# A change to a kernel

A Trainium2 kernel in raw Bass. Each change is traced through the code before it is run; then its result is given, and at the end why.

## The inputs

From the reference program:

~~~python
kernel_name = 'mk_conv_preact_d4_conv_nchw8_r4_adc212'
~~~

The reference program's inputs, by name, type and shape:

~~~text
x: float32 [2, 8, 256, 256]
L0_conv_w1: float32 [8, 256, 1024]
L0_conv_b1: float32 [8, 1024]
L0_conv_w2: float32 [8, 1024, 256]
L0_conv_b2: float32 [8, 256]
L1_conv_weight: float32 [8, 8, 3, 3]
L1_conv_bias: float32 [8]
L2_conv_w1: float32 [8, 256, 1024]
L2_conv_b1: float32 [8, 1024]
L2_conv_w2: float32 [8, 1024, 256]
L2_conv_b2: float32 [8, 256]
L3_conv_w1: float32 [8, 256, 1024]
L3_conv_b1: float32 [8, 1024]
L3_conv_w2: float32 [8, 1024, 256]
L3_conv_b2: float32 [8, 256]
~~~

## The kernel

This version passes the check below. Parts that the changes do not touch are left out, as marked.

~~~python
from contextlib import ExitStack
import concourse.bass as bass
import concourse.mybir as mybir
F32 = mybir.dt.float32
F32R = mybir.dt.float32r
ALU = mybir.AluOpType
ACT = mybir.ActivationFunctionType
AX = mybir.AxisListType
B, C, N, D, H = 2, 8, 256, 256, 1024
PART = 128
DC = D // PART
NC = N // PART
TOK = B * N
HT = H // PART
NPAIR = C // 2
LAYERS = 3
EXPERTS = LAYERS * C
BCOLS = C * HT + C * DC
GN_EPS = 1e-5
RING = 4
GROUPS = 2
SPAN = PART // GROUPS
SQUARE = 32
# ... lines 24 to 34 left out
BOTH = tuple(range(B))
HALVED = (C - 1, C)
PASSES = [(E, bs) for E in range(EXPERTS) for bs in (((0,), (1,)) if E in HALVED else (BOTH,))]
UNITS = HT * len(PASSES)
FINAL = len(PASSES) - 1
def pass_of(E, b):
    return next(p for p, (e, bs) in enumerate(PASSES) if e == E and b in bs)
def first_pass(E):
    return pass_of(E, 0)
def last_pass(E):
    return pass_of(E, B - 1)
def unit(p, t):
    return HT * p + t
# ... lines 48 to 51 left out
SPLITS = [(p, b) for p, (E, bs) in enumerate(PASSES) for b in bs]
def split_no(p, b):
    return SPLITS.index((p, b))
def evicted_by(p):
    return DC * (p + 1)
PA, PB, PC, PD = (pass_of(E, b) for E in HALVED for b in range(B))
def split_steps():
    at = {}
    for p, b in SPLITS[2:]:
        if p == PD:
            at[unit(PC, 6)] = (p, b)
        elif p != PC:
            at[unit(p - 1, (5 if p == 2 else 2) + 2 * b)] = (p, b)
    return at
# ... lines 66 to 68 left out
def split_by(E, k):
    return 8 * E + [chunk(E, i) for i in range(8)].index(k) + 1
def weight_steps():
    at = {0: [(0, 2)], 1: [(0, 3), (0, 4)], 2: [(0, 5), (0, 6)], 3: [(0, 7)]}
    for E in range(1, EXPERTS):
        p = first_pass(E) - 1
        steps = [unit(p, t) for t in range(HT)]
        if E == 1:
            steps = [3, 4, 4, 5, 5, 6, 7, 7]
        elif E == C:
            steps = [unit(q, t) for q in (PA, PB) for t in (1, 3, 5, 7)]
        elif E == C + 1:
            steps = [unit(PC, 7)] + [unit(PD, t) for t in range(1, 8)]
        for k, u in enumerate(steps):
            at.setdefault(u, []).append((E, k))
    return at
SPLIT_AT = split_steps()
WEIGHTS_AT = weight_steps()
TURNS = (11, 13, 14, 15, 25, 27, 29, 31)
# ... lines 88 to 135 stand in the diff
    parts = []
    while d < end:
        n = min(end, (d // SPAN + 1) * SPAN) - d
        parts.append((j, n, d // PART, d % PART // SPAN, d % SPAN))
        d, j = d + n, j + n
    return parts
PIECES_BACK = sum(len(rows_back(k)) for k in range(NBLK))
def blocks(q):
    b, i = divmod(q, TILES)
    return b, slice(2 * i, min(2 * i + 2, NBLK))
def tile_width(q):
    b, own = blocks(q)
    return own.stop - own.start
def build(nc, x, w1, b1, w2, b2, cw, cb, out):
    x1_dram = nc.dram_tensor("x1_scratch", (C, DP, TOK), F32, kind="Internal").ap()
    with ExitStack() as ctx:
        def sb(name, shape, dt=F32, where=ctx):
            return where.enter_context(nc.sbuf_tensor(name, shape, dt))
        def bank(name):
            return ctx.enter_context(nc.psum_tensor(name, [PART, 512], F32))
        def sem(name):
            return ctx.enter_context(nc.semaphore(name))
# ... lines 158 to 162 left out
        XT = sb("XT", [PART, DC, C, B, N])
        W1raw = sb("W1raw", [PART, DC, H])
        W2raw = sb("W2raw", [PART, HT, D])
        W1h = sb("W1h", [PART, 2, DC, H], F32R)
        W1l = sb("W1l", [PART, 2, DC, H], F32R)
        W2h = sb("W2h", [PART, 2, HT, D], F32R)
        W2l = sb("W2l", [PART, 2, HT, D], F32R)
        XN = sb("XN", [PART, DC, B, N])
        Xh = sb("Xh", [PART, 2, DC, B, N], F32R)
# ... lines 172 to 192 stand in the diff
        member = sb("member", [PART, NPAIR, 2, ROWS])
        group = sb("group", [PART, NPAIR])
        of_group = sb("of_group", [PART, NPAIR, 2])
        conv_bias = sb("conv_bias", [PART, C])
        conv_mean = sb("conv_mean", [PART, 1])
        conv_abs = sb("conv_abs", [PART, C * KS * KS])
        conv_sum = sb("conv_sum", [PART, 1])
# ... lines 200 to 207 left out
        with ExitStack() as use:
            NAT = sb("NAT", [PART, NPAIR, B, 2, NC, D], F32, use)
        with ExitStack() as use:
            XFIN = sb("XFIN", [PART, 2, DC, B, N], F32, use)
            OUTT = sb("OUTT", [PART, B, NC * D], F32, use)
        XC = sb("XC", [PART, B, NBLK, NP])
# ... lines 214 to 217 left out
        ACC = [[bank(f"ACC_{i}_{m}") for m in range(DC)] for i in range(2)]
        STAT = bank("STAT")
        TR = bank("TR")
        ROT = [ACC[1][0], ACC[1][1], ACC[0][0], ACC[0][1]]
        x_first = [sem(f"x_first{i}") for i in range(2 * B)]
        x_in = [sem(f"x_in{g}") for g in range(1, NPAIR)]
        w1_first = [sem(f"w1_first{hh}") for hh in range(2)]
        w2_first = [sem(f"w2_first{hh}") for hh in range(2)]
        w1_in, w2_in, bias_in, conv_in = sem("w1_in"), sem("w2_in"), sem("bias_in"), sem("conv_in")
        consts, diag_zero = sem("consts"), sem("diag_zero")
        in_turned = sem("in_turned")
# ... lines 229 to 236 stand in the diff
                                                 sem("g2_done"))
        evicted = sem("evicted")
        prep = sem("prep")
        x1_out, xc_in = sem("x1_out"), sem("xc_in")
        x1_last = [sem(f"x1_last{b}") for b in range(B)]
        xc_last = [sem(f"xc_last{b}") for b in range(B)]
        cst_done, pads = sem("cst_done"), sem("pads")
        cn_done, chi, clo, conv_mm, cadded = (sem("cn_done"), sem("chi"), sem("clo"), sem("conv_mm"), sem("cadded"))
        mean_fixed = sem("mean_fixed")
        x2_in = [sem(f"x2_in{b}") for b in range(B)]
        out_evac = sem("out_evac")
        final_in, final_done, final_dve = sem("final_in"), sem("final_done"), sem("final_dve")
        out_st = [sem(f"out_st{b}") for b in range(B)]
        block = ctx.enter_context(nc.Block())
# ... lines 251 to 256 stand in the diff
            return (ACC[PC % 2] + [TR])[q % BANKS]
        def w1_loaded(E):
            return 16 * min(E, C - 1) + 16 * GROUPS * max(E + 1 - C, 0)
        def w2_columns(w, E):
            return w.rearrange("p t (c g i) -> p (t c) g i", c=DC, g=GROUPS)
        def w2_stored(w, E):
            if E < C or E == EXPERTS - 1:
# ... lines 264 to 271 left out
        def same_slot(p):
            E, bs = PASSES[p]
            return [pass_of(E - 2, b) for b in bs] if E >= 2 else []
        @block.sync
        def _(sp):
# ... lines 277 to 280 left out
            def load_squares(g, e):
                for b in range(B):
                    for k in range(NSQ):
                        own = x[b, 2 * g + e, 0, SQUARE * k:SQUARE * (k + 1)]
                        runs = bass.AP(tensor=own.tensor, offset=own.offset,
# ... lines 286 to 288 left out
            def load_biases():
                for f in range(LAYERS):
# ... lines 291 to 293 left out
            def load_w1(E):
                f, e = divmod(E, C)
                wait(sp, wlo, split_by(E - 1, 3) if E else 0)
# ... lines 297 to 302 left out
            def load_w2(E):
                f, e = divmod(E, C)
                wait(sp, wlo, 8 * E)
# ... lines 306 to 326 left out
            def load_conv():
# ... lines 328 to 332 left out
                sp.dma_start(conv_bias[:], cb.unsqueeze(0).broadcast_to([PART, C])).then_inc(conv_in, 16)
            def store_x1(e, bs, done):
                sp.wait_ge(evicted, evicted_by(pass_of(e, bs[-1])))
                cols = slice(bs[0] * N, (bs[-1] + 1) * N)
                rows = x1_dram[e, :, cols].rearrange("r (b n) -> r b n", n=N)
                for i, b in enumerate(bs):
                    sp.dma_start(rows[1:D + 1, i].rearrange("(c p) n -> p c n", p=PART), XT[:, :, e, b]
                                 ).then_inc(done, 16)
                    sp.dma_start(rows[D + 1:DP, i], XT[PART - 1:PART, DC - 1, e, b].unsqueeze(1)
                                 .broadcast_to([1, DP - D - 1, N])).then_inc(done, 16)
                sp.dma_start(rows[0:1], XT[0:1, 0, e, bs[0]:bs[-1] + 1]).then_inc(done, 16)
# ... lines 344 to 352 left out
            def give_back(q):
                b, own = blocks(q)
                sp.wait_ge(cadded, q + 1)
                for j, n, c, g, i in rows_back(own.start):
                    sp.dma_start(XT[GROUPS * i + g:GROUPS * (i + n):GROUPS, c, :, b],
                                 XC[j * C:(j + n) * C, b, own.start, 1:N + 1]).then_inc(x2_in[b], 16)
            for E in range(3, C + 1):
                store_x1(E - 3, BOTH, x1_out)
                load_w1(E)
                for e in READ_BACK.get(E, ()):
                    load_xc(e, BOTH, x1_out, 80 * (E - 2), xc_in)
# ... lines 364 to 369 left out
            store_x1(C - 2, BOTH, x1_out)
            load_xc(C - 2, BOTH, x1_out, 80 * (C - 1), xc_in)
# ... lines 372 to 384 left out
            def store_out(e, b, n):
# ... lines 386 to 394 left out
                for k in range(NSQ):
                    own = out[b, e, 0, run * k:run * (k + 1)]
                    runs = bass.AP(tensor=own.tensor, offset=own.offset,
# ... lines 398 to 413 left out
        def _(pool):
            nc.gpsimd.memset(ident[:], 0.0).then_inc(diag_zero, 1)
            nc.gpsimd.memset(ones_mean[:], 1.0 / PART).then_inc(consts, 1)
            nc.gpsimd.memset(half[:], -0.5).then_inc(consts, 1)
# ... lines 418 to 421 left out
                                    pattern=[[-1, PART]], channel_multiplier=1).then_inc(consts, 1)
            pool.wait_ge(diag_zero, 3)
            for kw in range(KS):
                nc.gpsimd.affine_select(out=diag[:, kw], in_=diag[:, kw], compare_op=ALU.not_equal, fill=1.0,
                                        base=C * (1 - kw), pattern=[[-1, C], [-C, ROWS]], channel_multiplier=1
                                        ).then_inc(consts, 1)
            nc.gpsimd.affine_select(out=member[:], in_=member[:], compare_op=ALU.not_equal, fill=1.0, base=0,
# ... lines 429 to 438 stand in the diff
                nc.gpsimd.tensor_copy(XC[:, b, :, 0:1], XC[:, b, :, 1:2]).then_inc(pads, 1)
                nc.gpsimd.tensor_copy(XC[:, b, :, NP - 1:NP], XC[:, b, :, N:N + 1]).then_inc(pads, 1)
                pool.wait_ge(pads, 2 + 2 * b)
            def normalise_tile(q):
                b, own = blocks(q)
                if q == 0:
                    pool.wait_ge(prep, 5 + KS + KS * (KS + 2))
                wait(pool, conv_mm, q - CRING + 1)
                nc.gpsimd.tensor_scalar(CN[:, q % CRING, 0:tile_width(q)], XC[:, b, own], CST[:, b:b + 1],
                                        CST[:, B + b:B + b + 1], ALU.mult, ALU.add).then_inc(cn_done, 1)
            for J in range(NJOBS):
                rstd(J)
                if J == 0:
                    pool.wait_ge(bias_in, 16 * 2 * LAYERS)
                    nc.gpsimd.tensor_copy(bias2_apart[:].rearrange("r (i g) -> r g i", g=GROUPS),
                                          bias2_rows[:].rearrange("r (g i) -> r g i", g=GROUPS)).then_inc(bias_moved, 1)
# ... lines 455 to 461 stand in the diff
        def _(act):
            def x_evac(i):
                e, b = divmod(i, B)
                act.wait_ge(in_tr, i + 1)
                if i < 4:
                    act.wait_ge(bn_done, i + 1)
                src = bank_of(i)
                nc.scalar.activation(XT[:, :, e, b], src[:].rearrange("p (c n) -> p c n", c=DC), ACT.Copy
                                     ).then_inc(in_evac_act, 1)
            def w_hi(E, k):
                par, free = E % 2, HT * (last_pass(E - 2) + 1) if E >= 2 else 0
                k = chunk(E, k)
                if k < 4:
                    hh, c = divmod(k, DC)
# ... lines 476 to 479 left out
                    wait(act, g1_done, free)
                    at = slice(hh * 512, hh * 512 + 512)
                    dst, src = W1h[:, par, c, at], W1raw[:, c, at]
                else:
# ... lines 484 to 487 left out
                    wait(act, g2_done, free)
                    at = slice(2 * (k - 4), 2 * (k - 4) + 2)
                    dst, src = w2_stored(W2h[:, par, at], E), w2_columns(W2raw[:, at], E)
                nc.scalar.activation(dst, src, ACT.Copy).then_inc(whi, 1)
            def x_hi(p, b):
                E = PASSES[p][0]
                par = E % 2
                act.wait_ge(xn_done, split_no(p, b) + 1)
                if E >= 2:
                    act.wait_ge(g1_done, HT * (pass_of(E - 2, b) + 1))
                nc.scalar.activation(Xh[:, par, :, b], XN[:, :, b], ACT.Copy).then_inc(xhi, 1)
            def gelu(u):
                p, t = divmod(u, HT)
                E, n = PASSES[p][0], width(p)
                f, e = divmod(E, C)
                act.wait_ge(g1_done, u + 1)
                wait(act, hlo, u - 1)
                act_of_layer = ACT.Gelu if f == LAYERS - 1 else ACT.Gelu_apprx_tanh
                col = HT * e + t
                nc.scalar.activation(HR[:, u % 2, 0:n], G1[u % 2][:, 0:n], act_of_layer,
                                     bias=BT1[:, f, col:col + 1]).then_inc(gelu_done, 1)
                act.wait_ge(gelu_done, u + 1)
                wait(act, g2_done, u - RING + 1)
                nc.scalar.activation(Hh[:, u % RING, 0:n], HR[:, u % 2, 0:n], ACT.Copy
                                     ).then_inc(hhi, 1)
            def conv_high(q):
                b, own = blocks(q)
                w = tile_width(q)
                if q == 0:
# ... lines 517 to 523 stand in the diff
            def give_back(q):
                b, own = blocks(q)
                if own.stop - own.start < 2:
                    return
                act.wait_ge(cadded, q + 1)
                for j, n, c, g, i in rows_back(own.stop - 1):
                    nc.scalar.dma_start(XT[GROUPS * i + g:GROUPS * (i + n):GROUPS, c, :, b],
                                        XC[j * C:(j + n) * C, b, own.stop - 1, 1:N + 1]).then_inc(x2_in[b], 16)
            for e in range(2):
# ... lines 533 to 539 stand in the diff
                w_hi(0, k)
            for b in range(B):
                x_hi(0, b)
            act.wait_ge(bias_tr, LAYERS + 2)
            nc.scalar.activation(BT1[:], TR[:, 0:LAYERS * C * HT].rearrange("p (f c) -> p f c", f=LAYERS), ACT.Copy
                                 ).then_inc(bias1_t, 1)
# ... lines 546 to 548 left out
            for u in range(UNITS):
                p, t = divmod(u, HT)
                E = PASSES[p][0]
                if u == unit(PC, 0):
                    for q in range(B * TILES):
# ... lines 554 to 556 left out
                        if q == FIRST["round"]:
                            x_hi(PC, 0)
# ... lines 559 to 561 left out
                for weight in WEIGHTS_AT.get(u, ()):
# ... lines 563 to 570 left out
        def _(dve):
            def x_evac(i):
                e, b = divmod(i, B)
                dve.wait_ge(in_tr, i + 1)
                nc.vector.tensor_copy(XT[:, :, e, b], bank_of(i)[:].rearrange("p (c n) -> p c n", c=DC)
                                      ).then_inc(in_evac_dve, 1)
            def turn_in(g, i):
                e, b = divmod(i, B)
                if i == 0:
                    dve.wait_ge(x_in[g - 1], 16 * 2 * B * NSQ)
                src = NAT[:, g, b, e].rearrange("p c d -> p (c d)").rearrange("p (s c r) -> p c s r", c=DC, r=SQUARE)
# ... lines 582 to 589 stand in the diff
                            dve.wait_ge(in_turned, 2 * e - 4)
                        if of == 0:
                            dve.wait_ge(evicted, evicted_by(pass_of(e + i, b)))
                        elif of == 0.5:
# ... lines 594 to 637 stand in the diff
                k = chunk(E, k)
                if k < 4:
                    hh, c = divmod(k, DC)
                    at = slice(hh * 512, hh * 512 + 512)
                    dst, src, high = W1l[:, par, c, at], W1raw[:, c, at], W1h[:, par, c, at]
                else:
                    at = slice(2 * (k - 4), 2 * (k - 4) + 2)
                    dst, high = w2_stored(W2l[:, par, at], E), w2_stored(W2h[:, par, at], E)
                    src = w2_columns(W2raw[:, at], E)
                nc.vector.tensor_tensor(dst, src, high.bitcast(F32), ALU.subtract).then_inc(wlo, 1)
# ... lines 648 to 656 stand in the diff
                nc.vector.tensor_tensor(Xl[:, par, :, b], XN[:, :, b],
                                        Xh[:, par, :, b].bitcast(F32), ALU.subtract).then_inc(xlo, 1)
            def h_lo(u):
                n = width(u // HT)
                dve.wait_ge(hhi, u + 1)
                nc.vector.tensor_tensor(Hl[:, u % RING, 0:n], HR[:, u % 2, 0:n],
                                        Hh[:, u % RING, 0:n].bitcast(F32), ALU.subtract).then_inc(hlo, 1)
            def evict(p, bs=None):
                E, bs = PASSES[p][0], bs or PASSES[p][1]
                f, e = divmod(E, C)
                dve.wait_ge(g2_done, HT * (p + 1))
                own = slice(bs[0], bs[-1] + 1)
                cols = slice(0, width(p)) if len(bs) == len(PASSES[p][1]) else slice(bs[0] * N, (bs[-1] + 1) * N)
                for m in range(DC):
                    at = XT[:, m, e, own]
                    dst = XFIN[:, E % 2, m, own] if f == LAYERS - 1 else at
                    nc.vector.scalar_tensor_tensor(dst, acc(p, m)[:, cols].rearrange("p (b n) -> p b n", n=N),
                                                   BT2[:, f, e, m:m + 1], at, ALU.add, ALU.add).then_inc(evicted, 1)
            def turn_out(E, b):
                n = E - 2 * C
                dve.wait_ge(evicted, evicted_by(len(PASSES) - EXPERTS + E))
                wait(dve, out_st[b], stored(n))
                for c in range(DC):
                    dst = OUTT[:, b].rearrange("p (s c g o) -> p c s o g", c=DC, g=GROUPS, o=SQUARE // GROUPS)[:, c]
                    ins = nc.vector.transpose(dst, XFIN[:, E % 2, c, b].rearrange("p (i s) -> p s i", i=SQUARE))
                ins.then_inc(out_evac, 1)
            def add_final_bias():
                e = C - 1
                for m in range(DC):
# ... lines 686 to 700 stand in the diff
                nc.vector.tensor_scalar(conv_neg[:], conv_rep[:], 0.0, None, ALU.is_lt).then_inc(prep, 1)
                nc.vector.scalar_tensor_tensor(conv_abs[:], conv_out[:], -1.0, conv_out[:], ALU.mult, ALU.max,
                                               accum_out=conv_sum[:]).then_inc(prep, 1)
                for kw in range(KS):
                    nc.vector.tensor_reduce(mask[:, kw], diag[:, kw].rearrange("p c j -> p j c"), AX.X, ALU.add
                                            ).then_inc(prep, 1)
                nc.vector.tensor_reduce(group[:], member[:].rearrange("p g i j -> p g (i j)"), AX.X, ALU.add
                                        ).then_inc(prep, 1)
                dve.wait_ge(prep, 3 + KS)
                nc.vector.scalar_tensor_tensor(conv_sign[:], conv_rep[:], 0.0, conv_neg[:], ALU.is_gt, ALU.subtract
                                               ).then_inc(prep, 1)
                nc.vector.tensor_scalar(conv_mean[:], conv_sum[:], 1.0 / (C * KS * KS), None, ALU.mult
                                        ).then_inc(prep, 1)
            def bias_of_next():
                at = BT2[:, 1]
                nc.vector.tensor_tensor(at, at, conv_bias[:].unsqueeze(2).broadcast_to([PART, C, DC]), ALU.add)
            def band(kh):
# ... lines 718 to 720 left out
                for kw in range(KS):
                    nc.vector.tensor_tensor(band_tap[:, kw],
                                            sign[:, kh, kw:kw + 1].broadcast_to([PART, ROWS, C]),
                                            mask[:, kw].unsqueeze(2).broadcast_to([PART, ROWS, C]), ALU.mult
                                            ).then_inc(prep, 1)
                dve.wait_ge(prep, before + KS)
                nc.vector.tensor_tensor(band_sum[:], band_tap[:, 0], band_tap[:, 1], ALU.add).then_inc(prep, 1)
                dve.wait_ge(prep, before + KS + 1)
                nc.vector.tensor_tensor(BAND[:, kh], band_sum[:], band_tap[:, 2], ALU.add).then_inc(prep, 1)
            def conv_low(q):
# ... lines 731 to 733 left out
                nc.vector.tensor_tensor(Cl[:, q % CRING, 0:w], CN[:, q % CRING, 0:w],
                                        Ch[:, q % HRING, 0:w].bitcast(F32), ALU.subtract).then_inc(clo, 1)
            def conv_add(q):
                b, own = blocks(q)
                w = tile_width(q)
                dve.wait_ge(conv_mm, q + 1)
                at = XC[:, b, own, 1:N + 1]
                nc.vector.scalar_tensor_tensor(at, conv_bank(q)[:, 0:w * N].rearrange("p (k n) -> p k n", k=w),
                                               conv_mean[:, 0:1], at, ALU.mult, ALU.add).then_inc(cadded, 1)
            def beside_tile(q):
# ... lines 744 to 750 stand in the diff
                    deviate(LAST_JOB)
# ... lines 752 to 761 stand in the diff
                    deviate(FIRST_JOB)
# ... lines 763 to 769 stand in the diff
            for i in range(4):
# ... lines 771 to 786 stand in the diff
                x_evac(i)
            dve.wait_ge(bias1_t, 1)
            n = C * DC
            for f in range(LAYERS):
                at = LAYERS * C * HT + (f if f == 0 else LAYERS + f) * n
                nc.vector.tensor_copy(BT2[:, f], TR[:, at:at + n].rearrange("p (e m) -> p e m", e=C)).then_inc(bias2_t, 1)
            dve.wait_ge(bias2_t, LAYERS)
            for u in range(UNITS):
# ... lines 795 to 801 stand in the diff
                    for q in range(B * TILES):
                        if q + 1 < B * TILES:
                            conv_low(q + 1)
                        conv_add(q)
# ... lines 806 to 835 stand in the diff
                if u + 1 in SPLIT_AT:
                    norm(*SPLIT_AT[u + 1])
                if u in SPLIT_AT:
                    x_lo(*SPLIT_AT[u])
                if u == unit(FINAL - 1, 6):
                    add_final_bias()
                if E > 2 * C and t in (3, 5):
                    turn_out(E - 1, (t - 3) // 2)
                if u in TURNS:
                    turn_in(*divmod(TURNS.index(u) + 4 * B, 2 * B))
# ... lines 846 to 855 left out
        def _(pe):
            def x_transpose(i):
                e, b = divmod(i, B)
# ... lines 859 to 865 left out
                for c in range(DC):
                    for r in range(NC):
                        at = c * N + r * PART
                        ins = nc.tensor.transpose(dst[:, at:at + PART],
                                                  NAT[:, e // 2, b, e % 2, r, c * PART:(c + 1) * PART], ident[:])
                ins.then_inc(in_tr, 1)
            def stay_busy(n):
# ... lines 873 to 888 stand in the diff
                par, n = E % 2, width(p)
                wait(pe, gelu_done, u - 1)
                col = slice(t * PART, (t + 1) * PART)
                parts = [(w, xx, c) for c in range(DC) for w, xx in ((W1l, Xh), (W1h, Xl), (W1h, Xh))]
                if t == 0:
                    parts = [(w, Xh, c) for c in range(DC) for w in (W1l, W1h)] + [(W1h, Xl, c) for c in range(DC)]
# ... lines 895 to 898 left out
                for i, (w, xx, c) in enumerate(parts):
# ... lines 900 to 902 left out
                    ins = nc.tensor.matmul(G1[u % 2][:, 0:n], w[:, par, c, col], rhs,
                                           start=i == 0, stop=i == len(parts) - 1)
                ins.then_inc(g1_done, 1)
            def g2(u):
                p, t = divmod(u, HT)
# ... lines 908 to 911 left out
                if t == 0:
                    wait(pe, evicted, evicted_by(p - 2))
# ... lines 914 to 916 left out
                    if p == PC:
                        pe.wait_ge(cadded, B * TILES)
                high, low = Hh[:, u % RING, 0:n], Hl[:, u % RING, 0:n]
                for m in range(DC):
                    col = slice(m * PART, (m + 1) * PART)
# ... lines 922 to 924 left out
                for m in range(DC):
                    col = slice(m * PART, (m + 1) * PART)
                    ins = nc.tensor.matmul(acc(p, m), W2h[:, par, t, col], low, start=False, stop=t == HT - 1)
                ins.then_inc(g2_done, 1)
            def final_residual(b):
# ... lines 930 to 932 left out
                for r in range(NC):
                    for c in range(DC):
                        at = r * D + c * PART
                        nc.tensor.matmul(ACC[FINAL % 2][b][:, at:at + PART].rearrange("p (g i) -> p i g", g=GROUPS),
                                         XT[:, c, C - 1, b, r * PART:(r + 1) * PART], ident[:],
                                         start=r == 0 and c == 0, stop=False, is_transpose=True)
            def final_g2(u):
# ... lines 940 to 945 left out
                for b in range(B):
                    for r in range(NC):
                        own = slice(b * N + r * PART, b * N + (r + 1) * PART)
                        for i, (high, w) in enumerate(((Hh, W2l), (Hh, W2h), (Hl, W2h))):
                            ins = nc.tensor.matmul(ACC[FINAL % 2][b][:, r * D:(r + 1) * D], high[:, u % RING, own],
                                                   w[:, par, t], start=False,
                                                   stop=t == HT - 1 and r == NC - 1 and i == 2)
                    if t == HT - 1:
                        ins.then_inc(final_done, 1)
                if t < HT - 1:
                    ins.then_inc(g2_done, 1)
            def conv_tile(q):
                w = tile_width(q)
                if q == 0:
                    pe.wait_ge(prep, 5 + KS + KS * (KS + 2))
                    pe.wait_ge(evicted, evicted_by(PA))
                pe.wait_ge(chi, q + 1)
                wait(pe, cadded, q - BANKS + 1)
                parts = [(xx, ring, kh) for xx, ring in ((Ch, HRING), (Cl, CRING)) for kh in range(KS)]
                for i, (xx, ring, kh) in enumerate(parts):
                    if i == KS:
                        pe.wait_ge(clo, q + 1)
                    ins = nc.tensor.matmul(conv_bank(q)[:, 0:w * N].rearrange("p (k n) -> p k n", k=w),
                                           BAND[:, kh].rearrange("p j o -> p (j o)"),
                                           xx[:, q % ring, 0:w, kh:kh + N], start=i == 0, stop=i == len(parts) - 1)
                ins.then_inc(conv_mm, 1)
# ... lines 972 to 980 left out
            pe.wait_ge(bias_in, 16 * 2 * LAYERS)
            for f in range(LAYERS):
                nc.tensor.transpose(TR[:, f * C * HT:(f + 1) * C * HT], bias1_rows[:, f, :],
                                    ident[0:C * HT, 0:C * HT]).then_inc(bias_tr, 1)
            n = LAYERS * C * DC
            pe.wait_ge(bias_moved, 1)
            for i, rows in enumerate((bias2_rows, bias2_apart)):
                at = LAYERS * C * HT + i * n
                nc.tensor.transpose(TR[:, at:at + n], rows[:], ident[0:n, 0:n]).then_inc(bias_tr, 1)
            for i in range(4, 8):
                x_transpose(i)
            for u in range(UNITS):
                p, t = divmod(u, HT)
                E = PASSES[p][0]
                if u == unit(PC, 0):
# ... lines 996 to 998 left out
                    for q in range(1, B * TILES):
                        conv_tile(q)
                        if q == LAST["mean"]:
                            mean_over_partitions(LAST_JOB)
                        if q == LAST["mean"] + 1:
                            variance_over_partitions(LAST_JOB)
                        if q == FIRST["mean"]:
                            mean_over_partitions(FIRST_JOB)
                        if q == FIRST["mean"] + 1:
                            variance_over_partitions(FIRST_JOB)
# ... lines 1009 to 1011 left out
                elif u >= 2 and not (p == PC and t < 2):
# ... lines 1013 to 1015 left out
                for J in jobs_at("mean", u):
                    mean_over_partitions(J)
                for J in jobs_at("variance", u):
# ... lines 1019 to 1041 left out
~~~

## The check

Each version is built for the chip and then run in the instruction-level simulator with its race detector on. The run must end, and the outputs must be finite and agree with the reference within bounds. A version can fail by a data race, a semaphore race, a deadlock, NaN or inf, wrong values, a read of memory that it has not written, or a refusal by the build. The simulator fills memory that was never written with NaN and refuses most reads of bytes that still belong to an earlier tile.

## Change 1, to the kernel above

~~~diff
--- before.py
+++ after.py
@@ -88,48 +88,45 @@
 READ_BACK = {5: (0,), 6: (1, 2), 7: (3,), 8: (4, 5)}
 LAST = dict(evict=0, sums=1, aggregate=1, mean=3, eps=5, scale=6)
 FIRST = dict(sums=14, aggregate=14, mean=15, eps=16, scale=17, split=18, round=19)
-def usual(p):
-    return dict(sums=unit(p, 0), aggregate=unit(p, 1), mean=unit(p, 3), variance=unit(p, 5), eps=unit(p, 6),
-                scale=unit(p, 7))
+def usual(p, sums):
+    return dict(sums=sums, aggregate=unit(p, 1), mean=unit(p, 3), variance=unit(p, 5), eps=unit(p, 6), scale=unit(p, 7))
 JOBS = [
-    (0, BOTH, -1, {}),
-    (2, BOTH, -1, dict(early=8, sums=9, aggregate=9, mean=10, variance=11, eps=12, scale=12)),
-    (4, BOTH, -1, usual(2)),
-    (0, BOTH, 0, usual(3)),
-    (6, BOTH, -1, usual(4)),
-    (2, BOTH, 0, usual(5)),
-    (4, BOTH, 0, usual(PA)),
-    (6, (0,), 0, dict(early=unit(PA, 6), sums=unit(PB, 2), aggregate=unit(PB, 2), mean=unit(PB, 3),
-                      variance=unit(PB, 4), eps=unit(PB, 4), scale=unit(PB, 5))),
-    (6, (1,), 0, dict(early=unit(PB, 6))),
-    (0, (0,), 0.5, {}),
-    (0, (1,), 0.5, dict(sums=unit(PC, 2), aggregate=unit(PC, 2), mean=unit(PC, 4), variance=unit(PC, 5),
-                        eps=unit(PC, 5), scale=unit(PC, 5))),
-    (2, BOTH, 0.5, usual(PD)),
-    (4, BOTH, 0.5, usual(pass_of(10, 0))),
-    (6, BOTH, 0.5, usual(pass_of(12, 0))),
-    (0, BOTH, 1, usual(pass_of(14, 0))),
-    (2, BOTH, 1, usual(pass_of(16, 0))),
-    (4, BOTH, 1, usual(pass_of(18, 0))),
-    (6, BOTH, 1, usual(pass_of(20, 0))),
+    ((0,), BOTH, -1, {}),
+    ((2,), BOTH, -1, dict(early=8, sums={2: 9}, aggregate=9, mean=10, variance=11, eps=12, scale=12)),
+    ((4,), BOTH, -1, usual(2, {4: unit(2, 0)})),
+    ((6,), BOTH, -1, usual(4, {6: unit(4, 0)})),
+    ((0, 2, 4), BOTH, 0, usual(PA, {0: unit(3, 0), 2: unit(5, 0), 4: unit(PA, 0)})),
+    ((6,), (0,), 0, dict(early=unit(PA, 6), sums={6: unit(PB, 2)}, aggregate=unit(PB, 2), mean=unit(PB, 3),
+                         variance=unit(PB, 4), eps=unit(PB, 4), scale=unit(PB, 5))),
+    ((6,), (1,), 0, dict(early=unit(PB, 6))),
+    ((0,), (0,), 0.5, {}),
+    ((0,), (1,), 0.5, dict(sums={0: unit(PC, 2)}, aggregate=unit(PC, 2), mean=unit(PC, 4), variance=unit(PC, 5),
+                           eps=unit(PC, 5), scale=unit(PC, 5))),
+    ((2,), BOTH, 0.5, usual(PD, {2: unit(PD, 0)})),
+    ((4, 6), BOTH, 0.5, usual(pass_of(10, 0), {6: unit(pass_of(9, 0), 4), 4: unit(pass_of(10, 0), 0)})),
+    ((0, 2, 4), BOTH, 1, dict(sums={0: unit(pass_of(11, 0), 0), 2: unit(pass_of(13, 0), 0),
+                                    4: unit(pass_of(14, 0), 3)},
+                              aggregate=unit(pass_of(14, 0), 4), mean=unit(pass_of(14, 0), 5),
+                              variance=unit(pass_of(14, 0), 6), eps=unit(pass_of(14, 0), 7),
+                              scale=unit(pass_of(15, 0), 0))),
+    ((6,), BOTH, 1, usual(pass_of(20, 0), {6: unit(pass_of(20, 0), 0)})),
 ]
+PAIRS = 3
 NJOBS = len(JOBS)
-CONV_JOBS = {b: [J for J, (e, bs, of, _) in enumerate(JOBS) if of == 0 and b in bs] for b in range(B)}
-LAST_CONV_JOB = {b: max(CONV_JOBS[b]) for b in range(B)}
+LAST_CONV_JOB = {b: max(J for J, (_, bs, of, _) in enumerate(JOBS) if of == 0 and b in bs) for b in range(B)}
 LAST_JOB = LAST_CONV_JOB[B - 1]
 FIRST_JOB = LAST_JOB + 1
 def jobs_at(stage, u):
     return [J for J, job in enumerate(JOBS) if job[3].get(stage) == u]
+def made_by(E):
+    return (-1, 0.5, 1)[E // C]
+def place(of):
+    return (-1, 0, 0.5, 1).index(of)
 def job_of(E, b):
-    f, e = divmod(E, C)
-    of = (-1, 0.5, 1)[f]
-    return next(J for J, job in enumerate(JOBS) if job[2] == of and job[0] == e - e % 2 and b in job[1])
-def halves(J):
-    return (0,) if JOBS[J][2] == 0 else (0, 1)
-def scaled(J):
-    return sum(len(halves(j)) for j in range(J))
+    e = E % C
+    return next(J for J, job in enumerate(JOBS) if job[2] == made_by(E) and e - e % 2 in job[0] and b in job[1])
 def weighed(J):
-    return sum(len(job[1]) for job in JOBS[:J])
+    return sum(len(job[0]) * len(job[1]) for job in JOBS[:J])
 def rows_back(k):
     d, end = OUTR * k, min(OUTR * (k + 1), D)
     j = 1
@@ -172,21 +169,21 @@
         Xl = sb("Xl", [PART, 2, DC, B, N], F32R)
         ident = sb("ident", [PART, PART])
         ones_mean = sb("ones_mean", [PART, PART])
-        half = sb("half", [PART, B])
+        half = sb("half", [PART, PAIRS, B])
         gelu_table = sb("gelu_table", [PART, B])
         bias1_rows = sb("bias1_rows", [C * HT, LAYERS, PART])
         bias2_rows = sb("bias2_rows", [LAYERS * C * DC, PART])
         bias2_apart = sb("bias2_apart", [LAYERS * C * DC, PART])
         BT1 = sb("BT1", [PART, LAYERS, C * HT])
         BT2 = sb("BT2", [PART, LAYERS, C, DC])
-        BN = sb("BN", [PART, 2, B, 2, 6])
-        MV = sb("MV", [PART, B, 2])
-        NEG = sb("NEG", [PART, B])
-        DM = sb("DM", [PART, B])
-        Q = sb("Q", [PART, B])
-        VE = sb("VE", [PART, B])
-        RS = sb("RS", [PART, B])
-        ST = sb("ST", [PART, NJOBS, 2, 2 * B])
+        BN = sb("BN", [PART, NPAIR, B, 2, 6])
+        MV = sb("MV", [PART, PAIRS, B, 2])
+        DM = sb("DM", [PART, PAIRS, B])
+        SQ = sb("SQ", [PART, PAIRS, B])
+        Q = sb("Q", [PART, PAIRS, B])
+        VE = sb("VE", [PART, PAIRS, B])
+        NEG = sb("NEG", [PART, LAYERS + 1, NPAIR, 2, B])
+        RS = sb("RS", [PART, LAYERS + 1, NPAIR, B])
         CST = sb("CST", [PART, 2 * B])
         conv_rep = sb("conv_rep", [PART, C, KS * KS])
         conv_out = sb("conv_out", [PART, C * KS * KS])
@@ -229,8 +226,9 @@
         in_tr, in_evac_act, in_evac_dve = sem("in_tr"), sem("in_evac_act"), sem("in_evac_dve")
         bias_moved, bias_tr, bias1_t, bias2_t = sem("bias_moved"), sem("bias_tr"), sem("bias1_t"), sem("bias2_t")
         bn_done, mv_done, mean_mm, dm_done = sem("bn_done"), sem("mv_done"), sem("mean_mm"), sem("dm_done")
-        q_done, var_mm, ve_done, rs_done, st_done = (sem("q_done"), sem("var_mm"), sem("ve_done"), sem("rs_done"),
-                                                     sem("st_done"))
+        sq_done = sem("sq_done")
+        q_done, var_mm, ve_done, rs_done, neg_done = (sem("q_done"), sem("var_mm"), sem("ve_done"), sem("rs_done"),
+                                                     sem("neg_done"))
         whi, wlo = sem("whi"), sem("wlo")
         xn_done, xhi, xlo = sem("xn_done"), sem("xhi"), sem("xlo")
         g1_done, gelu_done, hhi, hlo, g2_done = (sem("g1_done"), sem("gelu_done"), sem("hhi"), sem("hlo"),
@@ -251,6 +249,14 @@
         def wait(eng, s, value):
             if value > 0:
                 eng.wait_ge(s, value)
+        def of_job(J, t):
+            es, bs, _, _ = JOBS[J]
+            return t[:, 0:len(es), bs[0]:bs[-1] + 1]
+        def stat(J, i):
+            return of_job(J, STAT[:, PAIRS * B * i:PAIRS * B * (i + 1)].rearrange("p (k b) -> p k b", b=B))
+        def kept(J, t):
+            es, bs, of, _ = JOBS[J]
+            return t[:, place(of), es[0] // 2:es[0] // 2 + len(es)]
         def acc(p, m):
             return ACC[p % 2][m][:, 0:width(p)]
         def conv_bank(q):
@@ -429,10 +435,10 @@
                                     pattern=[[-2, NPAIR], [-1, 2], [-C, ROWS]], channel_multiplier=1
                                     ).then_inc(consts, 1)
             def rstd(J):
-                bs = JOBS[J][1]
-                own = slice(bs[0], bs[-1] + 1)
+                es, bs, of, _ = JOBS[J]
                 pool.wait_ge(ve_done, J + 1)
-                nc.gpsimd.tensor_tensor(RS[:, own], VE[:, own], half[:, own], ALU.pow).then_inc(rs_done, 1)
+                nc.gpsimd.tensor_tensor(kept(J, RS)[:, :, bs[0]:bs[-1] + 1], of_job(J, VE), of_job(J, half), ALU.pow
+                                        ).then_inc(rs_done, 1)
             def double_edges(b):
                 pool.wait_ge(xc_in, 16 * B * (C - 1))
                 pool.wait_ge(xc_last[b], 16)
@@ -455,7 +461,7 @@
                 for b in range(B):
                     if J == LAST_CONV_JOB[b]:
                         double_edges(b)
-                        pool.wait_ge(cst_done, 2 + 2 * b)
+                        pool.wait_ge(cst_done, 3 + 3 * b)
                         for q in range(b * TILES, (b + 1) * TILES):
                             normalise_tile(q)
         @block.scalar
@@ -517,7 +523,7 @@
                     act.wait_ge(prep, 5 + KS + KS * (KS + 2))
                 if q % TILES == 0:
                     act.wait_ge(pads, 2 + 2 * b)
-                    act.wait_ge(cst_done, 2 + 2 * b)
+                    act.wait_ge(cst_done, 3 + 3 * b)
                 wait(act, conv_mm, q - HRING + 1)
                 nc.scalar.activation(Ch[:, q % HRING, 0:w], XC[:, b, own], ACT.Identity, bias=CST[:, B + b:B + b + 1],
                                      scale=CST[:, b:b + 1]).then_inc(chi, 1)
@@ -533,7 +539,7 @@
                 nc.scalar.dma_start(NAT[:, 0, 1, e], x[1, e].rearrange("(c p) d -> p c d", p=PART)
                                     ).then_inc(x_first[B * e + 1], 16)
             act.wait_ge(consts, 2)
-            nc.scalar.activation(gelu_table[:], half[:], ACT.Gelu_apprx_tanh)
+            nc.scalar.activation(gelu_table[:], half[:, 0], ACT.Gelu_apprx_tanh)
             for i in range(4):
                 x_evac(i)
             for k in range(2):
@@ -582,8 +588,9 @@
                 for c in range(DC):
                     ins = nc.vector.transpose(XT[:, c, 2 * g + e, b].rearrange("p (i s) -> p s i", i=SQUARE), src[:, c])
                 ins.then_inc(in_turned, 1)
-            def sums(J, channels=(0, 1)):
-                e, bs, of, steps = JOBS[J]
+            summed, fixed = [0], [0]
+            def sums(J, e, channels=(0, 1)):
+                _, bs, of, _ = JOBS[J]
                 for b in bs:
                     for i in channels:
                         if of == -1 and e >= 4:
@@ -594,44 +601,43 @@
                             dve.wait_ge(x2_in[b], 16 * PIECES_BACK)
                         elif of == 1:
                             dve.wait_ge(evicted, evicted_by(pass_of(C + e + i, b)))
-                        nc.vector.bn_stats(BN[:, J % 2, b, i], XT[:, :, e + i, b]).then_inc(bn_done, 1)
+                        nc.vector.bn_stats(BN[:, e // 2, b, i], XT[:, :, e + i, b]).then_inc(bn_done, 1)
+                        summed[0] += 1
                 if of == 0.5:
-                    dve.wait_ge(bn_done, 2 * (weighed(J) + len(bs)))
+                    dve.wait_ge(bn_done, summed[0])
                     for i in channels:
-                        at = BN[:, J % 2, bs[0]:bs[-1] + 1, i, 1:5:3]
+                        at = BN[:, e // 2, bs[0]:bs[-1] + 1, i, 1:5:3]
                         nc.vector.tensor_scalar(at, at, conv_bias[:, e + i:e + i + 1], None, ALU.add
                                                 ).then_inc(mean_fixed, 1)
+                        fixed[0] += 1
             def aggregate(J):
-                bs = JOBS[J][1]
-                dve.wait_ge(bn_done, 2 * (weighed(J) + len(bs)))
-                if JOBS[J][2] == 0.5:
-                    dve.wait_ge(mean_fixed, 2 * (J - FIRST_JOB + 1))
-                for b in bs:
-                    nc.vector.bn_aggr(MV[:, b], BN[:, J % 2, b].rearrange("p i s -> p (i s)")).then_inc(mv_done, 1)
+                es, bs, of, _ = JOBS[J]
+                dve.wait_ge(bn_done, summed[0])
+                wait(dve, mean_fixed, fixed[0])
+                for k, e in enumerate(es):
+                    for b in bs:
+                        nc.vector.bn_aggr(MV[:, k, b], BN[:, e // 2, b].rearrange("p i s -> p (i s)")).then_inc(mv_done, 1)
             def deviate(J):
-                bs = JOBS[J][1]
-                own = slice(bs[0], bs[-1] + 1)
+                es, bs, of, _ = JOBS[J]
+                mv = of_job(J, MV)
                 dve.wait_ge(mean_mm, J + 1)
-                nc.vector.tensor_scalar(NEG[:, own], STAT[:, own], -1.0, None, ALU.mult)
-                nc.vector.tensor_tensor(DM[:, own], MV[:, own, 0], STAT[:, own], ALU.subtract).then_inc(dm_done, 1)
+                nc.vector.tensor_tensor(of_job(J, DM), mv[:, :, :, 0], stat(J, 0), ALU.subtract).then_inc(dm_done, 1)
                 dve.wait_ge(dm_done, J + 1)
-                for b in bs:
-                    nc.vector.scalar_tensor_tensor(Q[:, b:b + 1], DM[:, b:b + 1], DM[:, b:b + 1], MV[:, b, 1:2],
-                                                   ALU.mult, ALU.add).then_inc(q_done, 1)
+                nc.vector.tensor_tensor(of_job(J, SQ), of_job(J, DM), of_job(J, DM), ALU.mult).then_inc(sq_done, 1)
+                dve.wait_ge(sq_done, J + 1)
+                nc.vector.tensor_tensor(of_job(J, Q), of_job(J, SQ), mv[:, :, :, 1], ALU.add).then_inc(q_done, 1)
+                neg = kept(J, NEG)[:, :, :, bs[0]:bs[-1] + 1]
+                if of != 0.5:
+                    nc.vector.tensor_scalar(neg[:, :, 0], stat(J, 0), -1.0, None, ALU.mult).then_inc(neg_done, 1)
+                    return
+                for k, e in enumerate(es):
+                    for i in range(2):
+                        ins = nc.vector.tensor_scalar(neg[:, k, i], stat(J, 0)[:, k], -1.0, conv_bias[:, e + i:e + i + 1],
+                                                      ALU.mult, ALU.add)
+                ins.then_inc(neg_done, 1)
             def add_eps(J):
-                bs = JOBS[J][1]
                 dve.wait_ge(var_mm, J + 1)
-                nc.vector.tensor_scalar(VE[:, bs[0]:bs[-1] + 1], STAT[:, B + bs[0]:B + bs[-1] + 1], GN_EPS, None,
-                                        ALU.add).then_inc(ve_done, 1)
-            def scale_shift(J, only=None):
-                e, bs, of, _ = JOBS[J]
-                own, shift = slice(bs[0], bs[-1] + 1), slice(B + bs[0], B + bs[-1] + 1)
-                dve.wait_ge(rs_done, J + 1)
-                for i in halves(J) if only is None else (only,):
-                    nc.vector.tensor_copy(ST[:, J, i, own], RS[:, own])
-                    bias = conv_bias[:, e + i:e + i + 1] if of == 0.5 else 0.0
-                    nc.vector.scalar_tensor_tensor(ST[:, J, i, shift], NEG[:, own], bias, RS[:, own],
-                                                   ALU.add, ALU.mult).then_inc(st_done, 1)
+                nc.vector.tensor_scalar(of_job(J, VE), stat(J, 1), GN_EPS, None, ALU.add).then_inc(ve_done, 1)
             def w_lo(E, k):
                 par = E % 2
                 dve.wait_ge(whi, 8 * E + k + 1)
@@ -648,9 +654,12 @@
             def norm(p, b):
                 E = PASSES[p][0]
                 J = job_of(E, b)
-                dve.wait_ge(st_done, scaled(J) + E % 2 + 1)
-                nc.vector.tensor_scalar(XN[:, :, b], XT[:, :, E % C, b], ST[:, J, E % 2, b:b + 1],
-                                        ST[:, J, E % 2, B + b:B + b + 1], ALU.mult, ALU.add).then_inc(xn_done, 1)
+                l, g = place(made_by(E)), E % C // 2
+                i = E % 2 if made_by(E) == 0.5 else 0
+                dve.wait_ge(neg_done, J + 1)
+                dve.wait_ge(rs_done, J + 1)
+                nc.vector.tensor_scalar(XN[:, :, b], XT[:, :, E % C, b], NEG[:, l, g, i, b:b + 1],
+                                        RS[:, l, g, b:b + 1], ALU.add, ALU.mult).then_inc(xn_done, 1)
             def x_lo(p, b):
                 par = PASSES[p][0] % 2
                 dve.wait_ge(xhi, split_no(p, b) + 1)
@@ -686,15 +695,17 @@
                     at = XT[:, m, e]
                     nc.vector.tensor_scalar(at, at, BT2[:, LAYERS - 1, e, m:m + 1], None, ALU.add).then_inc(final_in, 1)
             def to_partitions(b):
-                dve.wait_ge(st_done, scaled(LAST_CONV_JOB[b] + 1))
-                for g, J in enumerate(CONV_JOBS[b]):
-                    nc.vector.tensor_scalar(of_group[:, g, :], ST[:, J, 0, b:2 * B:B], group[:, g:g + 1], None, ALU.mult
-                                            ).then_inc(cst_done, 1) if g == NPAIR - 1 else (
-                        nc.vector.tensor_scalar(of_group[:, g, :], ST[:, J, 0, b:2 * B:B], group[:, g:g + 1], None,
-                                                ALU.mult))
-                dve.wait_ge(cst_done, 2 * b + 1)
+                dve.wait_ge(neg_done, LAST_CONV_JOB[b] + 1)
+                dve.wait_ge(rs_done, LAST_CONV_JOB[b] + 1)
+                nc.vector.tensor_tensor(of_group[:, :, 0], RS[:, place(0), :, b], group[:], ALU.mult)
+                nc.vector.tensor_tensor(of_group[:, :, 1], NEG[:, place(0), :, 0, b], group[:], ALU.mult
+                                        ).then_inc(cst_done, 1)
+                dve.wait_ge(cst_done, 3 * b + 1)
                 nc.vector.tensor_reduce(CST[:, b:2 * B:B], of_group[:].rearrange("p g s -> p s g"), AX.X, ALU.add
                                         ).then_inc(cst_done, 1)
+                dve.wait_ge(cst_done, 3 * b + 2)
+                shift = CST[:, B + b:B + b + 1]
+                nc.vector.tensor_tensor(shift, shift, CST[:, b:b + 1], ALU.mult).then_inc(cst_done, 1)
             def signs_and_means():
                 dve.wait_ge(conv_in, 16 * (C + 2))
                 dve.wait_ge(consts, 4 + KS)
@@ -744,7 +755,7 @@
                 if q == LAST["evict"]:
                     evict(PB)
                 if q == LAST["sums"]:
-                    sums(LAST_JOB, (1,))
+                    sums(LAST_JOB, C - 2, (1,))
                 if q == LAST["aggregate"]:
                     aggregate(LAST_JOB)
                 if q == LAST["mean"]:
@@ -752,10 +763,9 @@
                 if q == LAST["eps"]:
                     add_eps(LAST_JOB)
                 if q == LAST["scale"]:
-                    scale_shift(LAST_JOB)
                     to_partitions(B - 1)
                 if q == FIRST["sums"]:
-                    sums(FIRST_JOB)
+                    sums(FIRST_JOB, 0)
                 if q == FIRST["aggregate"]:
                     aggregate(FIRST_JOB)
                 if q == FIRST["mean"]:
@@ -763,7 +773,6 @@
                 if q == FIRST["eps"]:
                     add_eps(FIRST_JOB)
                 if q == FIRST["scale"]:
-                    scale_shift(FIRST_JOB)
                     norm(PC, 0)
                 if q == FIRST["split"]:
                     x_lo(PC, 0)
@@ -771,16 +780,15 @@
                 e, b = divmod(i, B)
                 dve.wait_ge(in_tr, i + 1)
                 nc.vector.bn_stats(BN[:, 0, b, e], ROT[i][:]).then_inc(bn_done, 1)
+                summed[0] += 1
             aggregate(0)
             deviate(0)
             add_eps(0)
             w_lo(0, 0)
             w_lo(0, 1)
-            scale_shift(0, 0)
             dve.wait_ge(in_evac_act, B * 2)
             for b in range(B):
                 norm(0, b)
-            scale_shift(0, 1)
             for b in range(B):
                 x_lo(0, b)
             for i in (5, 7):
@@ -795,7 +803,7 @@
                 p, t = divmod(u, HT)
                 E = PASSES[p][0]
                 for J in jobs_at("aggregate", u):
-                    if JOBS[J][3]["sums"] != u:
+                    if "early" not in JOBS[J][3]:
                         aggregate(J)
                 if u == unit(PC, 0):
                     conv_low(0)
@@ -806,30 +814,29 @@
                         beside_tile(q)
                 if t == 2 and p > 0 and p != PC:
                     evict(p - 1)
-                for J in jobs_at("sums", u):
+                for J in jobs_at("aggregate", u):
                     if "early" in JOBS[J][3]:
-                        sums(J, (1,))
+                        sums(J, JOBS[J][0][0], (1,))
                         aggregate(J)
                 h_lo(u)
                 for weight in WEIGHTS_AT.get(u, ()):
                     w_lo(*weight)
                 for J in range(NJOBS):
-                    e, bs, of, steps = JOBS[J]
+                    es, bs, of, steps = JOBS[J]
                     if steps.get("early") == u:
                         if u == 8:
                             for i in (7, 8):
                                 dve.wait_ge(*evacuated(i))
-                        sums(J, (0,))
-                    if steps.get("sums") == u and "early" not in steps:
-                        sums(J)
-                        if steps["aggregate"] == u:
-                            aggregate(J)
+                        sums(J, es[0], (0,))
+                    if "early" not in steps:
+                        for e in es:
+                            if steps.get("sums", {}).get(e) == u:
+                                sums(J, e)
                     if steps.get("mean") == u:
                         deviate(J)
                     if steps.get("eps") == u:
                         add_eps(J)
                     if steps.get("scale") == u:
-                        scale_shift(J)
                         for b in range(B):
                             if J == LAST_CONV_JOB[b]:
                                 to_partitions(b)
@@ -873,16 +880,13 @@
                 for _ in range(n):
                     nc.tensor.matmul(G1[1][:, 0:PART], ident[:], ones_mean[:], start=True, stop=True)
             def mean_over_partitions(J):
-                bs = JOBS[J][1]
-                pe.wait_ge(mv_done, weighed(J) + len(bs))
+                pe.wait_ge(mv_done, weighed(J + 1))
                 wait(pe, ve_done, J)
-                nc.tensor.matmul(STAT[:, bs[0]:bs[-1] + 1], ones_mean[:], MV[:, bs[0]:bs[-1] + 1, 0], start=True,
-                                 stop=True).then_inc(mean_mm, 1)
+                nc.tensor.matmul(stat(J, 0), ones_mean[:], of_job(J, MV)[:, :, :, 0], start=True, stop=True
+                                 ).then_inc(mean_mm, 1)
             def variance_over_partitions(J):
-                bs = JOBS[J][1]
-                pe.wait_ge(q_done, weighed(J) + len(bs))
-                nc.tensor.matmul(STAT[:, B + bs[0]:B + bs[-1] + 1], ones_mean[:], Q[:, bs[0]:bs[-1] + 1], start=True,
-                                 stop=True).then_inc(var_mm, 1)
+                pe.wait_ge(q_done, J + 1)
+                nc.tensor.matmul(stat(J, 1), ones_mean[:], of_job(J, Q), start=True, stop=True).then_inc(var_mm, 1)
             def g1(u):
                 p, t = divmod(u, HT)
                 E, bs = PASSES[p]
~~~

### Trace

1. Hunks in order.
- JOBS: `es` tuples, per-pair `sums` dicts, merged jobs (0,2,4), (4,6), (0,2,4); `halves`/`scaled` removed, `made_by`/`place` added, `weighed` counts pairs × batches.
- Buffers: `half`, `MV`, `DM`, `SQ`, `Q`, `VE` get a PAIRS axis; `BN` is indexed by pair; `NEG`, `RS` are kept per layer and pair; `ST` is gone.
- Semaphores: `st_done` replaced by `neg_done`; `sq_done` new.
- Helpers `of_job`, `stat`, `kept`; `stat(J, 0)` is STAT columns 0:6, `stat(J, 1)` is 6:12.
- Pool `rstd`: new shapes; `cst_done` waits become 3+3b on Pool and ACT; the table warm-up reads `half[:, 0]`.
- DVE `sums`, `aggregate`, `deviate`, `add_eps`: rewritten with counters; `scale_shift` removed.
- `norm` becomes (x + NEG) * RS; `to_partitions` does three counted steps.
- `beside_tile`, prologue and unit loop: new call sites; the place where `aggregate` is called moves.
- PE mean and variance matmuls: new operands and waits.

2. Pass numbers. E below 7 has p = E; E=7 gives PA=7, PB=8; E=8 gives PC=9, PD=10; from E=9, p = E+2. Job indices: 0 to 3 are of=-1, 4 is (0,2,4) of=0, 5 and 6 are pair 6 split by batch, 7 and 8 are pair 0 of=0.5 split by batch. LAST_JOB is 6 and FIRST_JOB is 7, in sequence.

3. Does `mv_done` count correctly? Job 0 gives 2 increments, `weighed(1)` = 2. Job 4 gives 3·2 = 6; the earlier total is 8, so `weighed(5)` = 14. Jobs 5 to 8 add 1 each. It closes on `sum(len(job[0]) * len(job[1]) for job in JOBS[:J])`.

4. BN reuse. Job 4 writes BN pair 0 at u=24, pair 1 at u=40 and pair 2 at u=56, then aggregates at u=57. Jobs 1, 2 and 3 aggregated at 9, 17 and 33, so pairs 1, 2 and 3 are free. Eviction for pair 4 needs pass 5, done at unit(6,2)=50. No deadlock and no early overwrite. The wait on `summed[0]` counts only DVE's own earlier issues, so it ends.

5. `cst_done` for b=0: increments 1, 2, 3; for b=1: 4, 5, 6. Pool waits 3 and 6. The shift product is sum(NEG) times sum(RS), each nonzero only for the partition's own group, so it equals NEG·RS. `of_group` is written by two DVE ops with only the second counted. Completion of the second is what `dve.wait_ge(cst_done, 3 * b + 1)` sees; the removed loop used one count for its last instruction as well. No fault is found from the printed lines.

6. Call order in unit u=unit(PC,2)=74. Job 8 has `sums={0: unit(PC, 2)}, aggregate=unit(PC, 2)` and no "early". The top of the unit runs `if "early" not in JOBS[J][3]: aggregate(J)`. Only later does `if steps.get("sums", {}).get(e) == u: sums(J, e)` run, and the old trailing `aggregate(J)` is removed. So `bn_aggr` for batch 1 reads BN[:, 0, 1], which job 4 wrote at u=24: statistics from before the convolution. They are finite, and `norm` for PC/PD batch 1 uses them. Mean and variance would lack the convolution and its bias. That gives wrong values, on every schedule. Job 5 takes the "early" route, which sums channel 1 first, and is sound; the other jobs have aggregate after their last sums (for example job 11: unit(16,3), then unit(16,4)).

7. STAT bank in `deviate`. Old order: NEG and DM both read STAT before `dm_done`, so both preceded `q_done`. New order: DM reads STAT, SQ, then Q with `.then_inc(q_done, 1)`, and only then `nc.vector.tensor_scalar(neg[:, :, 0], stat(J, 0), -1.0, ...)` reads STAT again. PE's matmul has `pe.wait_ge(q_done, J + 1)` and writes `stat(J, 1)`, columns 6:12 of the same bank, on all 128 partitions. Is the NEG read ordered before that write?

8. Job 0: `q_done` reaches 1 when Q completes. From there DVE issues the NEG read, whose only increment is `neg_done`, and then `add_eps(0)`, which waits `var_mm >= 1`. Hence every DVE increment after the NEG read except `neg_done` comes behind the variance matmul itself. `neg_done` is a new name, and the unchanged left-out PE lines cannot wait on it; the changed PE lines do not. So nothing can order the read before the matmul, whatever stands in the left-out prologue, and nothing makes the read wait for it.

9. Does disjointness of columns save it? The Trainium skill's PSUM page says two engines on the same bank and 32-partition quadrant at once raise `PSUM_COLLISION`, even at disjoint columns, and tells authors to guard by bank. The kernel elsewhere keeps this discipline: ACT's `x_evac` waits `bn_done` before reading a bank that DVE reads, and DVE waits `bias1_t` before reading TR. Here the guard is missing.

10. Later jobs. In the conv phase, job 6 runs `deviate` in `beside_tile(3)`. PE's variance follows `conv_tile(4)`, whose `clo` wait of 5 is met by `conv_low(4)`, issued before `deviate`. So it too rests on `q_done` alone. For of=0.5 jobs the window is wider: two `tensor_scalar` reads per pair come after `q_done`. The next mean matmul is guarded by `wait(pe, ve_done, J)`, which follows the NEG reads on DVE, so only the variance matmul is exposed.

11. Remaining checks. `VE` to `RS` is ordered by `ve_done`. `norm` waits both `neg_done` and `rs_done` at J+1. Overwriting `Q`, `SQ` or `DM` for the next job comes after that job's `mean_mm`, which PE issues behind `ve_done` of the previous one, hence after its variance matmul. `half` is written whole by the memset. Growth of the buffers is small, and ST is dropped.

12. Weighing. Two faults stand. The stale aggregate of job 8 gives wrong numbers. The STAT access pair is unordered from job 0, in the prologue, on every schedule, and the race detector covers bank conflicts. It is met first. The forecast is a data race on the STAT bank between DVE's NEG read and PE's variance matmul; should the detector not count it, wrong values would follow.

Verdict before the run: it fails with a data race (chance of passing: 3 in 100).

### Result

The version failed with a data race.

~~~text
PsumBankConflict: PSUM bank conflict (core 0): PE WRITE(STAT) and the earlier DVE READ(STAT) both use PSUM bank 6, partitions 0-31, and nothing orders them: the earlier instruction is DVE instruction #10 and engine PE is only synchronized with DVE instructions through #9.
Prior Instruction I-2586 : DVE TensorScalarPtr out=[dt.float32@NEG_set:[[64, 128], [1, 2]]] in=[dt.float32@STAT_set:[[512, 128], [1, 2]], -1] op0=AluOpType.mult reverse0=False op1=AluOpType.bypass reverse1=False apply_transpose=False is_tensor_scalar_addr=False is_scalar_tensor_tensor=False is_tensor_tensor_scan=False negate_second_output=False  update:S[neg_done]++1
Current Instruction I-4277 :  PE Matmult wait:S[q_done]>=1 out=[dt.float32@STAT_set+6:[[512, 128], [1, 2]]] in=[dt.float32@Q_set:[[6, 128], [1, 2]], dt.float32@ones_mean_set:[[128, 128], [1, 128]]] start_tensor_calc=True stop_tensor_calc=True tile_size=(128, 128) tile_position=(0, 0)  update:S[var_mm]++1
~~~

## Trying a fix

Steps 7 and 8 found this. DVE instruction #10, the `NEG` read of `STAT`, follows the instruction behind `q_done`, while PE's variance matmul into `STAT+6`, bank 6, waits only `q_done>=1` and covers DVE through #9. All `STAT` reads of `deviate` belong before `q_done`. Job 8's stale `aggregate`, found in step 6, needs mending too.

~~~diff
--- before.py
+++ after.py
@@ -623,17 +623,17 @@
                 dve.wait_ge(mean_mm, J + 1)
                 nc.vector.tensor_tensor(of_job(J, DM), mv[:, :, :, 0], stat(J, 0), ALU.subtract).then_inc(dm_done, 1)
+                neg = kept(J, NEG)[:, :, :, bs[0]:bs[-1] + 1]
+                if of != 0.5:
+                    nc.vector.tensor_scalar(neg[:, :, 0], stat(J, 0), -1.0, None, ALU.mult).then_inc(neg_done, 1)
+                else:
+                    for k, e in enumerate(es):
+                        for i in range(2):
+                            ins = nc.vector.tensor_scalar(neg[:, k, i], stat(J, 0)[:, k], -1.0,
+                                                          conv_bias[:, e + i:e + i + 1], ALU.mult, ALU.add)
+                    ins.then_inc(neg_done, 1)
                 dve.wait_ge(dm_done, J + 1)
                 nc.vector.tensor_tensor(of_job(J, SQ), of_job(J, DM), of_job(J, DM), ALU.mult).then_inc(sq_done, 1)
                 dve.wait_ge(sq_done, J + 1)
                 nc.vector.tensor_tensor(of_job(J, Q), of_job(J, SQ), mv[:, :, :, 1], ALU.add).then_inc(q_done, 1)
-                neg = kept(J, NEG)[:, :, :, bs[0]:bs[-1] + 1]
-                if of != 0.5:
-                    nc.vector.tensor_scalar(neg[:, :, 0], stat(J, 0), -1.0, None, ALU.mult).then_inc(neg_done, 1)
-                    return
-                for k, e in enumerate(es):
-                    for i in range(2):
-                        ins = nc.vector.tensor_scalar(neg[:, k, i], stat(J, 0)[:, k], -1.0, conv_bias[:, e + i:e + i + 1],
-                                                      ALU.mult, ALU.add)
-                ins.then_inc(neg_done, 1)
             def add_eps(J):
                 dve.wait_ge(var_mm, J + 1)
@@ -804,5 +804,5 @@
                 E = PASSES[p][0]
                 for J in jobs_at("aggregate", u):
-                    if "early" not in JOBS[J][3]:
+                    if "early" not in JOBS[J][3] and u not in JOBS[J][3]["sums"].values():
                         aggregate(J)
                 if u == unit(PC, 0):
@@ -833,4 +833,6 @@
                             if steps.get("sums", {}).get(e) == u:
                                 sums(J, e)
+                        if steps.get("aggregate") == u and u in steps["sums"].values():
+                            aggregate(J)
                     if steps.get("mean") == u:
                         deviate(J)
~~~

Every `STAT` read of `deviate` now precedes the instruction that raises `q_done`, so PE's wait covers them in every job. Job 8 aggregates after its sums, once, so `mv_done` still totals `weighed(J + 1)`, and its mean at `unit(PC, 4)` comes later. Counts and buffers stay the same. The remaining risk is a second fault hidden behind the early stop, in the merged jobs or in left-out lines. Chance of passing: 83 in 100.

The patched version failed with a data race.

~~~text
RaceCondition: Single-core race (core 0)
WRITE(VE) without proper synchronization with prior op READ(VE) which is Pool instruction #21, but this WRITE is only synchronized with Pool instructions through #20.
Prior Instruction I-449 :  PL TensorTensor wait:S[ve_done]>=5 out=[dt.float32@RS_set+8:[[32, 128], [1, 6]]] in=[dt.float32@VE_set:[[6, 128], [1, 6]], dt.float32@half_set:[[6, 128], [1, 6]]] op=AluOpType.pow  update:S[rs_done]++1
Current Instruction I-3147 : DVE TensorScalarPtr wait:S[var_mm]>=6 out=[dt.float32@VE_set:[[6, 128], [1, 1]]] in=[dt.float32@STAT_set+6:[[512, 128], [1, 1]], 0.00001] op0=AluOpType.add reverse0=False op1=AluOpType.bypass reverse1=False apply_transpose=False is_tensor_scalar_addr=False is_scalar_tensor_tensor=False is_tensor_tensor_scan=False negate_second_output=False  update:S[ve_done]++1
~~~

### A second try, on top of the first

The first fault is gone: PE's variance matmul passes, and a race that it hid shows. `ve_done>=5` and `rs_done` mark Pool instruction #21 as `rstd(4)`, which reads all six columns of `VE`. The DVE write, with `var_mm>=6` and one column, is `add_eps(5)`, synchronized with Pool only through #20. The chain through mean, `q_done` and `var_mm` never passes Pool. Before the change, every `scale_shift(J)` waited `rs_done` at J + 1 before the next `add_eps`. The change removed it and left that wait to `norm` and `to_partitions`; job 4 serves the convolution, so no `norm` uses it, and `to_partitions(0)` runs only after `add_eps(5)`. `add_eps(J)` must itself wait until `rs_done` is J, since it is the one writer of `VE`; that covers every job. `RS` and `NEG` have separate places per layer and pair, so they need no such wait.

~~~diff
--- before.py
+++ after.py
@@ -638,4 +638,5 @@
             def add_eps(J):
                 dve.wait_ge(var_mm, J + 1)
+                wait(dve, rs_done, J)
                 nc.vector.tensor_scalar(of_job(J, VE), stat(J, 1), GN_EPS, None, ALU.add).then_inc(ve_done, 1)
             def w_lo(E, k):
~~~

Pool raises `rs_done` to J only after `rstd(J - 1)` has finished, so each rewrite of `VE` follows its last read. The wait closes no cycle: `rstd(5)` precedes the tiles of batch 0 on Pool, and `rstd(6)` precedes those of batch 1, whose results DVE needs before `add_eps(7)`. The helper skips job 0. What remains is a possible value or ordering fault in the merged jobs that no run has yet reached. Chance of passing: 85 in 100.

The patched version passed the check.

The run confirms both orderings in the simulator; the patched version was not run on a chip. The patch cures the faults and keeps the merged jobs and the counters. It gives up two overlaps, both unsafe: the `NEG` reads beside the variance matmul, and `add_eps` of one job beside Pool's `rstd` of the job before. Job 8's moved `aggregate` follows from the code, but no run tested that hunk alone.

## Why change 1 failed

The rule that decides the first fault goes by bank and 32-partition quadrant: two engines may not use one PSUM bank in the same quadrant unordered, even at disjoint columns. In the passing kernel `NEG` was issued before `DM`, and DVE awaited `dm_done` before Q, so `q_done` covered both STAT reads.

A chip is exposed too. The PSUM page of the Trainium skill says that a TensorE write beside a VectorE read on one bank and quadrant raises `PSUM_COLLISION`, and that the reader mostly gets wrong data. No chip run is shown.

The second fault is a write after a read: a buffer that every job reuses may be rewritten only once its last reader, here Pool, has finished. `scale_shift` had supplied that through `rs_done`.

The trace in hindsight. Steps 7 to 9 decided the first run. Step 6 found job 8's stale aggregate, which is real by the code though no run reached it alone.

Step 6: "`norm` for PC/PD batch 1" is false: PC handles batch 0 only; job 8 serves batch 1 in PD and in pass 11 (E=9).

Step 12: "Two faults stand" is false: the second run showed a third. For `VE`, step 11 checked only that Pool's read follows the write, not that the next write follows the read. Job 4 has its eps at unit 62 and job 5 at unit 68, with no wait for `rs_done` on DVE between them. The patched version adds `wait(dve, rs_done, J)`.

To carry over. When a read of a PSUM bank is moved past the increment that another engine awaits before writing that bank, check that the awaited increment still covers the read, even at disjoint columns. When a helper is removed, list the waits that went with it and what they protected.
